# A change to a kernel

A Trainium2 kernel in Tile for eight cores. Each change is traced through the code before it is run; then its result is given, and at the end why.

## The inputs

From the reference program:

~~~python
kernel_name = 'mk_macaron_d1_jaxref_r4_d8c627'
~~~

The reference program's inputs, by name, type and shape, before any split over the cores:

~~~text
L0_attn_resid: bfloat16 [4, 1024, 512]
L0_attn_norm_w: bfloat16 [512]
L0_attn_W_skip: bfloat16 [512, 1024]
L0_attn_W_in: bfloat16 [512, 1024]
L0_attn_conv_w: bfloat16 [4, 1, 1024]
L0_attn_conv_b: bfloat16 [1024]
L0_attn_W_delta_1: bfloat16 [1024, 128]
L0_attn_W_delta_2: bfloat16 [128, 1024]
L0_attn_b_delta_2: bfloat16 [1024]
L0_attn_W_B: bfloat16 [1024, 16]
L0_attn_W_C: bfloat16 [1024, 16]
L0_attn_A_log: bfloat16 [1024, 16]
L0_attn_W_D: bfloat16 [1024]
L0_attn_W_out: bfloat16 [1024, 512]
L0_ffn_W_up: bfloat16 [2048, 512]
L0_ffn_W_gate: bfloat16 [2048, 512]
L0_ffn_W_down: bfloat16 [512, 2048]
~~~

## The kernel

This version passes the check below.

~~~python
import numpy as np
import concourse.bass as bass
from concourse import mybir
bf = mybir.dt.bfloat16
f32 = mybir.dt.float32
A = mybir.AluOpType
AF = mybir.ActivationFunctionType
AX = mybir.AxisListType
RG = [list(range(8))]
AB = ("core_a", "core_b")
ABH = ("core_a", "core_b", "hbm")
CHUNKS = [(0, 256), (256, 256), (512, 256), (768, 256)]
NE = 4
NS = 16
CLAG = 1
LAG = 4
START = 2
PRO = 0.5
AGW = 5
def input_shard_spec():
    return {
        "L0_attn_resid": (AB, None, None),
        "L0_attn_W_skip": (None, "hbm"),
        "L0_attn_W_in": (None, "hbm"),
        "L0_attn_conv_w": (None, None, "hbm"),
        "L0_attn_conv_b": ("hbm",),
        "L0_attn_W_delta_1": ("hbm", None),
        "L0_attn_W_delta_2": (None, "hbm"),
        "L0_attn_b_delta_2": ("hbm",),
        "L0_attn_W_B": ("hbm", None),
        "L0_attn_W_C": ("hbm", None),
        "L0_attn_A_log": ("hbm", None),
        "L0_attn_W_D": ("hbm",),
        "L0_attn_W_out": ("hbm", None),
        "L0_ffn_W_up": (ABH, None),
        "L0_ffn_W_gate": (ABH, None),
        "L0_ffn_W_down": (None, ABH),
    }
def kernel(tc, ins, outs):
    nc = tc.nc
    V, G, S, P = nc.vector, nc.gpsimd, nc.scalar, nc.tensor
    out = outs[0]
    sb = tc.sbuf_pool(name="const", bufs=1)
    with (
        tc.sbuf_pool(name="const", bufs=1) as cp,
        tc.sbuf_pool(name="work", bufs=2) as wp,
        tc.sbuf_pool(name="hp", bufs=3) as hp,
        tc.psum_pool(name="ps", bufs=4) as ps,
        tc.psum_pool(name="psb", bufs=3) as psb,
        tc.psum_pool(name="psy", bufs=1) as psy,
    ):
        def allgather(dst, src):
            with tc.collective(replica_groups=RG, shared_outs=[dst], sems=1) as cc:
                inc = cc.remote_dma_broadcast_einops(
                    dst, src, remote_sem=cc.sems[0], repeat="R p f -> S p R f")
                cc.wait_inc(cc.sems[0], inc, acquire=[dst])
        ta = wp.tile([128, 8, 512], bf, name="ta", tag="rv", bufs=2)
        tb = wp.tile([128, 8, 512], bf, name="tb", tag="rv", bufs=2)
        tq1 = wp.tile([128, 2048], bf, name="tq1", tag="dB", bufs=4)
        tq2 = wp.tile([128, 2048], bf, name="tq2", tag="dB", bufs=4)
        wu = ta[:, 0:2, :]
        wg = ta[:, 2:4, :]
        wd = ta[:, 4:6, :].rearrange("p a (b e) -> p (a b) e", e=256)
        junk = ta[:, 6:8, :].rearrange("p a d -> p (a d)")
        nc.sync.dma_start(out=wu, in_=ins["L0_ffn_W_up"].rearrange("(a p) d -> p a d", p=128))
        nc.scalar.dma_start(out=wg, in_=ins["L0_ffn_W_gate"].rearrange("(a p) d -> p a d", p=128))
        nc.sync.dma_start(out=wd, in_=ins["L0_ffn_W_down"].rearrange("(a p) e -> p a e", p=128))
        par_sp = nc.sync.partition_id() % 2
        xs = []
        resid = ins["L0_attn_resid"]
        for c, (st, L) in enumerate(CHUNKS):
            T = L // 2
            xc = cp.tile([128, 512], bf, name=f"x{c}")
            nc.sync.dma_start(
                out=xc[:], in_=resid[0, st:st + L, :].rearrange("(j t) d -> j t d", j=2)[bass.ds(par_sp, 1), :, :].rearrange("j t d -> (j t) d"))
            xs.append(xc)
        pb_v = (nc.vector.partition_id() // 2) * 2
        mate_v = pb_v + (nc.vector.partition_id() + 1) % 2
        mine_pe = (nc.tensor.partition_id() % 2) * 128
        other_pe = ((nc.tensor.partition_id() + 1) % 2) * 128
        ident = cp.tile([128, 128], bf, name="ident")
        idn = nc.inline_tensor(np.eye(128, dtype=np.float32))
        nc.gpsimd.dma_start(out=ident[:], in_=idn[:])
        ones = cp.tile([128, 128], f32, name="ones")
        G.memset(ones[:], 1.0)
        negh = cp.tile([128, 1], f32, name="negh")
        G.memset(negh[:], -0.5)
        stats = cp.tile([128, 3], f32, name="stats")
        V.tensor_reduce(out=stats[:, 0:1], in_=wu.rearrange("p a d -> p (a d)"), op=A.add, axis=AX.X, apply_absolute_value=True)
        S.activation(junk, wg.rearrange("p a d -> p (a d)"), AF.Abs, accum_out=stats[:, 1:2])
        V.tensor_reduce(out=stats[:, 2:3], in_=wd.rearrange("p a d -> p (a d)"), op=A.add, axis=AX.X, apply_absolute_value=True)
        stall = cp.tile([128, 8, 3], f32, name="stall")
        allgather(stall[:], stats[:])
        raws = []
        for iw, (w, na, nb) in enumerate(((wu, 2, 4), (wg, 2, 4), (wd, 4, 2))):
            pt = ps.tile([128, 1024], bf, name="pt", tag="w")
            for b_ in range(nb):
                for a_ in range(na):
                    k_ = b_ * na + a_ if iw == 2 else a_ * nb + b_
                    P.transpose(pt[:, k_ * 128:(k_ + 1) * 128], w[:, a_, b_ * 128:(b_ + 1) * 128], ident[:])
            raw = tb[:, iw * 2:iw * 2 + 2, :].rearrange("p a d -> p (a d)")
            S.copy(raw, pt[:])
            raws.append(raw)
        pst = ps.tile([128, 24], f32, name="pst", tag="w")
        P.matmul(pst[:], ones[:], stall[:].rearrange("p r k -> p (r k)"), start=True, stop=True)
        tot = cp.tile([128, 3], f32, name="tot")
        V.tensor_reduce(out=tot[:], in_=pst[:].rearrange("p (r k) -> p k r", k=3), op=A.add, axis=AX.X)
        scl = cp.tile([128, 3], f32, name="scl")
        V.tensor_scalar(out=scl[:], in0=tot[:], scalar1=1.0 / (2048 * 512), scalar2=1e-8, op0=A.mult, op1=A.add)
        thr = cp.tile([128, 3], f32, name="thr")
        V.tensor_scalar(out=thr[:], in0=scl[:], scalar1=0.5, scalar2=None, op0=A.mult)
        nthr = cp.tile([128, 3], f32, name="nthr")
        V.tensor_scalar(out=nthr[:], in0=scl[:], scalar1=-0.5, scalar2=None, op0=A.mult)
        fs = cp.tile([128, 1], f32, name="fs")
        V.tensor_scalar(out=fs[:], in0=scl[:, 0:1], scalar1=scl[:, 1:2], scalar2=0.25, op0=A.mult, op1=A.mult)
        V.tensor_scalar(out=fs[:], in0=fs[:], scalar1=scl[:, 2:3], scalar2=None, op0=A.mult)
        q1 = tq1[:]
        q2 = tq2[:, 0:1024]
        wq1 = cp.tile([128, 2, 8, 1024], bf, name="wq1")
        wq2 = cp.tile([128, 8, 1024], bf, name="wq2")
        def quant(dst, src, tmp, k):
            V.tensor_scalar(out=tmp, in0=src, scalar1=nthr[:, k:k + 1], scalar2=None, op0=A.is_lt)
            V.scalar_tensor_tensor(out=dst, in0=src, scalar=thr[:, k:k + 1], in1=tmp, op0=A.is_gt, op1=A.subtract)
        for a_ in range(2):
            for k in range(2):
                quant(q1[:, a_ * 1024 + k * 512:a_ * 1024 + (k + 1) * 512], raws[k][:, a_ * 512:(a_ + 1) * 512],
                      (junk, tq2[:, 1024:2048])[k][:, a_ * 512:(a_ + 1) * 512], k)
            allgather(wq1[:, a_, :, :], q1[:, a_ * 1024:(a_ + 1) * 1024])
        quant(q2, raws[2], tb[:, 6:8, :].rearrange("p a d -> p (a d)"), 2)
        allgather(wq2[:], q2)
        vt = cp.tile([128, 4, 8], f32, name="vt")
        win = cp.tile([128, 4, 512], bf, name="win")
        wsk = cp.tile([128, 4, 512], bf, name="wsk")
        w1 = cp.tile([128, 4, 128], bf, name="w1")
        w2 = cp.tile([128, 512], bf, name="w2")
        wbc = cp.tile([128, 4, 32], bf, name="wbc")
        alog = cp.tile([128, 4, 16], bf, name="alog")
        wout = cp.tile([128, 4, 512], bf, name="wout")
        cbm = cp.tile([128, 512], bf, name="cbm")
        A3 = cp.tile([128, 4, 16], f32, name="A3")
        dgw = cp.tile([128, 4, 4, 128], bf, name="dgw")
        dgD = cp.tile([128, 4, 128], bf, name="dgD")
        wD = cp.tile([128, 4], f32, name="wD")
        onesb = cp.tile([128, 1], bf, name="onesb")
        bcp = cp.tile([128, 2, 128], bf, name="bcp")
        NA = 4
        abuf = [cp.tile([128, 2, 256], f32, name=f"a{i}") for i in range(NA)]
        hst = cp.tile([128, 4, 16], bf, name="hst")
        sgu = cp.tile([128, 1], f32, name="sgu")
        V.tensor_scalar(out=sgu[:], in0=scl[:, 0:1], scalar1=0.5, scalar2=None, op0=A.mult)
        G.memset(cbm[:], 0.0)
        G.memset(onesb[:], 1.0)
        G.memset(bcp[:], 0.0)
        for at in abuf:
            G.memset(at[:], 0.0)
        vrow = wp.tile([8, 512], bf, name="vrow", tag="yg", bufs=2)
        nc.scalar.dma_start(out=vrow[0:4, :], in_=ins["L0_attn_conv_w"].rearrange("k o e -> k (o e)"))
        nc.scalar.dma_start(out=vrow[4:5, :], in_=ins["L0_attn_conv_b"][:].unsqueeze(0))
        nc.scalar.dma_start(out=vrow[5:6, :], in_=ins["L0_attn_b_delta_2"][:].unsqueeze(0))
        nc.scalar.dma_start(out=vrow[6:7, :], in_=ins["L0_attn_W_D"][:].unsqueeze(0))
        nc.scalar.dma_start(out=vrow[7:8, :], in_=ins["L0_attn_norm_w"][:].unsqueeze(0))
        nc.scalar.dma_start(out=cbm[0:1, :], in_=ins["L0_attn_conv_b"][:].unsqueeze(0))
        nc.scalar.dma_start(out=alog[:], in_=ins["L0_attn_A_log"].rearrange("(a p) e -> p a e", p=128))
        def diagonals():
            pv = ps.tile([128, 4, 8], bf, name="pv", tag="w")
            for a_ in range(4):
                P.transpose(pv[:, a_, :], vrow[:, a_ * 128:(a_ + 1) * 128], ident[0:8, 0:8])
            V.tensor_copy(vt[:], pv[:])
            S.activation(A3[:], alog[:], AF.Exp)
            V.tensor_scalar(out=wD[:], in0=vt[:, :, 6], scalar1=0.5, scalar2=None, op0=A.mult)
            for et in range(NE):
                for k in range(4):
                    V.tensor_scalar(out=dgw[:, et, k, :], in0=ident[:], scalar1=vt[:, et, k:k + 1], scalar2=None, op0=A.mult)
                V.tensor_scalar(out=dgD[:, et, :], in0=ident[:], scalar1=wD[:, et:et + 1], scalar2=None, op0=A.mult)
            V.tensor_scalar(out=A3[:], in0=A3[:], scalar1=-1.0, scalar2=None, op0=A.mult)
        def mixer_loads():
            nc.scalar.dma_start(out=win[:], in_=ins["L0_attn_W_in"].rearrange("(a p) e -> p a e", p=128))
            nc.scalar.dma_start(out=w1[:], in_=ins["L0_attn_W_delta_1"].rearrange("(a p) e -> p a e", p=128))
            nc.scalar.dma_start(out=wbc[:, :, 0:16], in_=ins["L0_attn_W_B"].rearrange("(a p) e -> p a e", p=128))
            nc.scalar.dma_start(out=wbc[:, :, 16:32], in_=ins["L0_attn_W_C"].rearrange("(a p) e -> p a e", p=128))
            nc.scalar.dma_start(out=wsk[:], in_=ins["L0_attn_W_skip"].rearrange("(a p) e -> p a e", p=128))
            nc.scalar.dma_start(out=w2[:], in_=ins["L0_attn_W_delta_2"][:, :])
            nc.scalar.dma_start(out=wout[:], in_=ins["L0_attn_W_out"].rearrange("(a p) e -> p a e", p=128))
        def mixer_scales():
            for a_ in range(4):
                V.tensor_scalar(out=win[:, a_, :], in0=win[:, a_, :], scalar1=vt[:, a_, 7:8], scalar2=None, op0=A.mult)
            G.tensor_scalar(out=w1[:], in0=w1[:], scalar1=0.5, scalar2=None, op0=A.mult)
            G.tensor_scalar(out=wbc[:, :, 0:16], in0=wbc[:, :, 0:16], scalar1=0.5, scalar2=None, op0=A.mult)
            G.tensor_scalar(out=wbc[:, :, 16:32], in0=wbc[:, :, 16:32], scalar1=0.25, scalar2=None, op0=A.mult)
            for a_ in range(4):
                V.tensor_scalar(out=wsk[:, a_, :], in0=wsk[:, a_, :], scalar1=vt[:, a_, 7:8], scalar2=None, op0=A.mult)
        def stats_of(x):
            bs = wp.tile([128, 6], f32, name="bs", tag="bs")
            V.bn_stats(bs[:], x)
            mv = wp.tile([128, 2], f32, name="mv", tag="mv")
            V.bn_aggr(mv[:], bs[:])
            r = wp.tile([128, 1], f32, name="r", tag="r")
            ve = wp.tile([128, 1], f32, name="ve", tag="ve")
            V.tensor_scalar(out=ve[:], in0=mv[:, 1:2], scalar1=1e-5, scalar2=None, op0=A.add)
            G.tensor_tensor(out=r[:], in0=ve[:], in1=negh[:], op=A.pow)
            return mv, r
        def transposed(xn, dst):
            pt = ps.tile([128, 4, 128], bf, name="ptx", tag="w")
            for k in range(4):
                P.transpose(pt[:, k, :], xn[:, k * 128:(k + 1) * 128], ident[:])
            yield
            S.copy(dst, pt[:].rearrange("p k t -> p (k t)"))
            yield
        def ffn(x, res, spare=False, early=False):
            xn = wp.tile([128, 512], bf, name="xn", tag="xn")
            mv, r = stats_of(x[:])
            yield
            V.tensor_scalar(out=xn[:], in0=x[:], scalar1=mv[:, 0:1], scalar2=r[:], op0=A.subtract, op1=A.mult)
            yield
            xT = wp.tile([128, 512], bf, name="xT", tag="xT")
            yield from transposed(xn, xT[:])
            if spare:
                hid = wp.tile([128, 16, 128], bf, name="hid", tag="cr", bufs=2)
            else:
                hid = wp.tile([128, 16, 128], bf, name="hid", tag="hid", bufs=1)
            def mm(g, off, pp):
                for i in range(4):
                    mt = g * 4 + i
                    for dk in range(4):
                        c0 = off + dk * 128
                        P.matmul(pp[:, i * 128:(i + 1) * 128], wq1[:, mt // 8, mt % 8, c0:c0 + 128], xT[:, dk * 128:(dk + 1) * 128], start=(dk == 0), stop=(dk == 3))
            def combine(g, th, pu, pg):
                vv = wp.tile([128, 512], bf, name="vv", tag="vv")
                V.scalar_tensor_tensor(out=vv[:], in0=th[:], scalar=1.0, in1=pu[:], op0=A.add, op1=A.mult)
                V.tensor_tensor(out=hid[:, g * 4:(g + 1) * 4, :].rearrange("p m t -> p (m t)"), in0=vv[:], in1=pg[:], op=A.mult)
            prev = None
            for g in range(4):
                if prev:
                    combine(*prev)
                    if early:
                        yield
                pu = ps.tile([128, 512], f32, name="pu", tag="w")
                mm(g, 0, pu)
                yield
                th = wp.tile([128, 512], bf, name="th", tag="th")
                S.activation(th[:], pu[:], AF.Tanh, scale=sgu[:])
                pg = ps.tile([128, 512], f32, name="pg", tag="w")
                mm(g, 512, pg)
                yield
                prev = (g, th, pu, pg)
            combine(*prev)
            pd = ps.tile([128, 512], f32, name="pd", tag="w")
            for mt in range(16):
                P.matmul(pd[:], hid[:, mt, :], wq2[:, mt % 8, (mt // 8) * 512:(mt // 8 + 1) * 512], start=(mt == 0), stop=(mt == 15))
                if mt % 4 == 3:
                    yield
            V.scalar_tensor_tensor(out=res[:], in0=pd[:], scalar=fs[:], in1=x[:], op0=A.mult, op1=A.add)
        state = {}
        def stA(c):
            st, L = CHUNKS[c]
            cs = state.setdefault(c, {})
            x1 = wp.tile([128, 512], f32, name="x1", tag="x1", bufs=4)
            yield from ffn(xs[c], x1, c == 1, c <= 1)
            ln = wp.tile([128, 512], bf, name="ln", tag="vv")
            mv, r1 = stats_of(x1[:])
            q_ = wp.tile([128, 2], f32, name="q_", tag="q_")
            G.tensor_tensor(out=q_[:, 0:1], in0=r1[:], in1=r1[:], op=A.mult)
            G.tensor_scalar(out=q_[:, 0:1], in0=q_[:, 0:1], scalar1=mv[:, 1:2], scalar2=1e-5, op0=A.mult, op1=A.add)
            G.tensor_tensor(out=q_[:, 1:2], in0=q_[:, 0:1], in1=negh[:], op=A.pow)
            yield
            V.tensor_scalar(out=ln[:], in0=x1[:], scalar1=mv[:, 0:1], scalar2=r1[:], op0=A.subtract, op1=A.mult)
            xr = wp.tile([128, 512], bf, name="xr", tag="xn")
            V.tensor_scalar(out=xr[:], in0=ln[:], scalar1=q_[:, 1:2], scalar2=None, op0=A.mult)
            G.tensor_tensor(out=x1[:], in0=x1[:], in1=ln[:], op=A.add)
            cs["xy"] = x1
            yield
            s1 = wp.tile([128, 512], bf, name="s1", tag="s1")
            yield from transposed(xr, s1[:])
            rv = wp.tile([128, 8, 512], bf, name="rv", tag="rv", bufs=2)
            allgather(rv[:], s1[:])
            for _ in range(AGW if c > 1 else 1):
                yield
            xp = wp.tile([128, 4, L + 4], bf, name="xp", tag="xp")
            if c == 0:
                V.memset(xp[:, :, 0:4], 0.0)
            else:
                V.tensor_copy(xp[:, :, 0:4], state[c - 1]["xp"][:, :, L:L + 4])
            cs["xp"] = xp
            V.tensor_copy(
                xp[:, :, 4:L + 4].rearrange("p k (j t) -> p j k t", j=2),
                rv[:, bass.ds(pb_v, 2), :].rearrange("p j (k t) -> p j k t", k=4))
            yield
        def stB(c):
            st, L = CHUNKS[c]
            cs = state[c]
            xp = cs["xp"]
            xi = wp.tile([128, 4, L], bf, name="xi", tag="xi")
            sk = wp.tile([128, 4, L], bf, name="sk", tag="sk")
            cs["sk"], cs["xi"] = sk, xi
            def silu2(dst, pp, name):
                fl = pp[:].rearrange("p a l -> p (a l)")
                th = wp.tile([128, 512], bf, name=name, tag="th")
                S.activation(th[:], fl, AF.Tanh, scale=0.5)
                yield
                V.scalar_tensor_tensor(out=dst.rearrange("p a l -> p (a l)"), in0=th[:], scalar=1.0, in1=fl, op0=A.add, op1=A.mult)
            def inproj(et):
                px = ps.tile([128, L + 4], f32, name="px", tag="w")
                for dk in range(4):
                    P.matmul(px[:], win[:, dk, et * 128:(et + 1) * 128], xp[:, dk, :], start=(dk == 0), stop=(dk == 3))
                return px
            def conv(et, pc, xe):
                o = pc[:, et % 2, :]
                P.matmul(o, cbm[:, et * 128:(et + 1) * 128], onesb[:].broadcast_to([128, L]), start=True, stop=False)
                for k in range(4):
                    P.matmul(o, dgw[:, et, k, :], xe[:, k + 1:k + 1 + L], start=False, stop=(k == 3))
            px, pend, pc = inproj(0), None, None
            yield
            for et in range(NE):
                xe = wp.tile([128, L + 4], bf, name="xe", tag="xe")
                S.copy(xe[:], px[:])
                if et + 1 < NE:
                    px = inproj(et + 1)
                yield
                if et % 2 == 0:
                    pc = ps.tile([128, 2, L], f32, name="pc", tag="w")
                conv(et, pc, xe)
                if et % 2 == 1:
                    yield
                    yield from silu2(xi[:, et - 1:et + 1, :], pc, "thc")
            yield
            s2 = wp.tile([128, 320], bf, name="s2", tag="s2")
            p1 = ps.tile([128, 320], f32, name="p1", tag="w")
            for et in range(NE):
                P.matmul(p1[:, 0:256], w1[:, et, :], xi[:, et, :], start=(et == 0), stop=(et == 3))
            for j in range(2):
                for et in range(NE):
                    P.matmul(p1[:, 256 + j * 32:288 + j * 32], xi[:, et, j * 128:(j + 1) * 128], wbc[:, et, :], start=(et == 0), stop=(et == 3))
            yield
            S.copy(s2[:], p1[:])
            r2v = wp.tile([128, 8, 320], bf, name="r2v", tag="rv", bufs=2)
            allgather(r2v[:], s2[:])
            for h2 in range(2):
                pk = ps.tile([128, 2, L], f32, name="pk", tag="w")
                for e2 in range(2):
                    et = h2 * 2 + e2
                    for dk in range(4):
                        P.matmul(pk[:, e2, :], wsk[:, dk, et * 128:(et + 1) * 128], xp[:, dk, 4:], start=(dk == 0), stop=(dk == 3))
                yield
                yield from silu2(sk[:, h2 * 2:h2 * 2 + 2, :], pk, "thk")
            yield
            d1 = wp.tile([128, 256], bf, name="d1", tag="d1")
            V.tensor_tensor(out=d1[:].unsqueeze(1), in0=r2v[:, bass.ds(pb_v, 1), 0:256], in1=r2v[:, bass.ds(pb_v + 1, 1), 0:256], op=A.add)
            V.tensor_tensor(out=bcp[:, :, 0:32].unsqueeze(1), in0=r2v[:, bass.ds(pb_v, 1), 256:320].rearrange("p r (j n) -> p r j n", j=2),
                            in1=r2v[:, bass.ds(pb_v + 1, 1), 256:320].rearrange("p r (j n) -> p r j n", j=2), op=A.add)
            yield
            pzs = []
            for h2 in range(2):
                pz = ps.tile([128, 2, L], f32, name="pz", tag="w")
                for e2 in range(2):
                    et = h2 * 2 + e2
                    P.matmul(pz[:, e2, :], w2[:, et * 128:(et + 1) * 128], d1[:], start=True, stop=True)
                pzs.append(pz)
            pct = ps.tile([16, 256], bf, name="pct", tag="w")
            for j in range(2):
                P.transpose(pct[:, j * 128:(j + 1) * 128], bcp[:, j, 16:32], ident[:])
            dB = [wp.tile([128, 16, 128], bf, name="dB", tag="dB", bufs=4) for _ in range(2)]
            cs["dB"] = dB
            def diag_b(j, n):
                if c == 0:
                    for m in range(n, n + 4):
                        V.tensor_scalar(out=dB[j][:, m, :], in0=ident[:], scalar1=bcp[:, j, m:m + 1], scalar2=None, op0=A.mult)
                else:
                    G.tensor_tensor(out=dB[j][:, n:n + 4, :], in0=ident[:].unsqueeze(1).broadcast_to([128, 4, 128]),
                                    in1=bcp[:, j, n:n + 4].unsqueeze(2).broadcast_to([128, 4, 128]), op=A.mult)
            diag_b(0, 0)
            diag_b(1, 0)
            yield
            ct = wp.tile([16, 256], bf, name="ct", tag="ct", bufs=1)
            S.copy(ct[:], pct[:])
            cd = nc.dram_tensor(f"c_rows{c}", [16, 256], bf)
            nc.sync.dma_start(out=cd[:, :], in_=ct[:])
            cr = wp.tile([128, 16, L], bf, name="cr", tag="cr", bufs=2)
            nc.sync.dma_start(out=cr[:], in_=cd[:, :].unsqueeze(0).broadcast_to([128, 16, L]))
            cs["cr"] = cr
            sa = wp.tile([128, 4, L], f32, name="sa", tag="sa", bufs=1)
            dl = wp.tile([128, 4, L], f32, name="dl", tag="dl")
            for et in range(NE):
                S.activation(dl[:, et, :], pzs[et // 2][:, et % 2, :], AF.Identity, bias=vt[:, et, 5:6])
            yield
            S.activation(sa[:], dl[:], AF.Abs)
            diag_b(0, 4)
            diag_b(1, 4)
            yield
            S.activation(sa[:], sa[:], AF.Exp, scale=-1.0)
            yield
            S.activation(sa[:], sa[:], AF.Ln, bias=1.0)
            yield
            diag_b(0, 8)
            diag_b(1, 8)
            yield
            V.scalar_tensor_tensor(out=dl[:], in0=dl[:], scalar=0.0, in1=sa[:], op0=A.max, op1=A.add)
            u = wp.tile([128, 4, L], bf, name="u", tag="u", bufs=1)
            V.tensor_tensor(out=u[:], in0=dl[:], in1=xi[:], op=A.mult)
            cs["dl"] = dl
            diag_b(0, 12)
            diag_b(1, 12)
            yield
            uT = wp.tile([128, 2, 512], bf, name="uT", tag="uT")
            pt = ps.tile([128, 2, 512], bf, name="ptu", tag="w")
            for j in range(2):
                for et in range(NE):
                    P.transpose(pt[:, j, et * 128:(et + 1) * 128], u[:, et, j * 128:(j + 1) * 128], ident[:])
            if c > 0:
                e0 = wp.tile([128, 4, 16], f32, name="e0", tag="e0", bufs=2)
                V.tensor_tensor(out=e0[:], in0=A3[:], in1=dl[:, :, 0:1].broadcast_to([128, 4, 16]), op=A.mult)
                cs["e0"] = e0
            yield
            S.copy(uT[:], pt[:])
            cs["uT"] = uT
            if c > 0:
                S.activation(e0[:], e0[:], AF.Exp)
            cs["ready"] = True
            yield
        NCH = len(CHUNKS)
        items = [(c, et, q, s) for c in range(NCH) for et in range(NE) for q in range(4) for s in range(2)]
        live = {}
        cur = {}
        def prep(i):
            c, et, q, s = items[i]
            L = CHUNKS[c][1]
            cs = state[c]
            if c > 0 and q == 0 and s == 0:
                v0 = wp.tile([128, 16], bf, name="v0", tag="v0")
                V.tensor_tensor(out=v0[:], in0=cs["e0"][:, et, :], in1=hst[:, et, :], op=A.mult)
                cs["v0"] = v0
            n0 = q * 4 + s * 2
            ub = psb.tile([128, 2, L], f32, name="ub", tag="ub")
            for j in range(2):
                P.matmul(ub[:, :, j * 128:(j + 1) * 128], cs["uT"][:, j, et * 128:(et + 1) * 128], cs["dB"][j][:, n0:n0 + 2, :], start=True, stop=(j == 1 or c == 0))
                if j == 0 and c > 0:
                    P.matmul(ub[:, :, 0:1], ident[:], cs["v0"][:, n0:n0 + 2].unsqueeze(2), start=False, stop=True)
            at = abuf[i % NA]
            for k in range(2):
                S.activation(at[:, k, 1:L], cs["dl"][:, et, 1:L], AF.Exp, scale=A3[:, et, n0 + k:n0 + k + 1])
            live[i] = (at, ub)
        def accum(i):
            c, et, q, s = items[i]
            cs = state[c]
            L = CHUNKS[c][1]
            if q == 0 and s == 0:
                cs["py"] = psy.tile([128, L], f32, name="py", tag="y")
                P.matmul(cs["py"][:], dgD[:, et, :], cs["xi"][:, et, :], start=True, stop=False)
            hc = live.pop(("hc", i))
            for k in range(2):
                P.matmul(cs["py"][:], ident[:], hc[:, k, :], start=False, stop=(q == 3 and s == 1 and k == 1))
        def gate(i):
            c, et, q, s = items[i]
            cs = state[c]
            if et == 0:
                cs["yg"] = wp.tile([128, 4, CHUNKS[c][1]], bf, name="yg", tag="yg", bufs=2)
            V.tensor_tensor(out=cs["yg"][:, et, :], in0=cs["py"][:], in1=cs["sk"][:, et, :], op=A.mult)
            if et == NE - 1:
                cs["gated"] = True
        def scan(i):
            c, et, q, s = items[i]
            cs = state[c]
            L = CHUNKS[c][1]
            at, ub = live.pop(i)
            h = hp.tile([128, 2, L], bf, name="h", tag="h", bufs=6)
            V.tensor_tensor_scan(h[:].rearrange("p n l -> p (n l)"), at[:].rearrange("p n l -> p (n l)"),
                                 ub[:].rearrange("p n l -> p (n l)"), 0.0, op0=A.mult, op1=A.add)
            live["h", i] = h
        def cmul(i):
            c, et, q, s = items[i]
            cs = state[c]
            L = CHUNKS[c][1]
            h = live.pop(("h", i))
            n0 = q * 4 + s * 2
            if c < NCH - 1:
                S.copy(hst[:, et, n0:n0 + 2].unsqueeze(2), h[:, :, L - 1:L])
            hc = hp.tile([128, 2, L], bf, name="hc", tag="hc", bufs=6)
            G.tensor_tensor(out=hc[:], in0=h[:], in1=cs["cr"][:, n0:n0 + 2, :], op=A.mult)
            live["hc", i] = hc
        def post(c):
            st, L = CHUNKS[c]
            cs = state[c]
            while "gated" not in cs:
                yield
            yg = cs["yg"]
            po = []
            for off in (other_pe, mine_pe):
                po.append(ps.tile([128, 512], f32, name="po", tag="w"))
                for et in range(NE):
                    P.matmul(po[-1][:], yg[:, et, bass.ds(off, 128)], wout[:, et, :], start=(et == 0), stop=(et == 3))
                yield
                if len(po) == 1:
                    s3 = wp.tile([128, 512], bf, name="s3", tag="s3", bufs=1)
                    S.activation(s3[:], po[0][:], AF.Copy, scale=0.5)
                    r3 = wp.tile([128, 8, 512], bf, name="r3", tag="rv", bufs=2)
                    allgather(r3[:], s3[:])
            x2 = cs["xy"]
            V.scalar_tensor_tensor(out=x2[:], in0=po[1][:], scalar=0.5, in1=x2[:], op0=A.mult, op1=A.add)
            for _ in range(AGW):
                yield
            V.tensor_tensor(out=x2[:].unsqueeze(1), in0=x2[:].unsqueeze(1), in1=r3[:, bass.ds(mate_v, 1), :], op=A.add)
            o = wp.tile([128, 512], bf, name="o", tag="o", bufs=1)
            yield from ffn(x2, o)
            r4 = wp.tile([128, 8, 512], bf, name="r4", tag="rv", bufs=2)
            allgather(r4[:], o[:])
            for b in range(4):
                nc.sync.dma_start(out=out[b, st:st + L, :].rearrange("(j t) d -> t j d", j=2), in_=r4[:, 2 * b:2 * b + 2, :])
            yield
        done = object()
        def run(*gs):
            gs = list(gs)
            while gs:
                gs = [g for g in gs if next(g, done) is not done]
        def then(*gs):
            for g in gs:
                yield from g
        E = mybir.EngineType
        with tc.manual_schedule(engines={E.PE, E.Activation, E.DVE}):
            a0, a1 = stA(0), stA(1)
            def adv(g, k):
                for _ in range(k):
                    next(g, None)
            adv(a0, 4)
            adv(a1, 4)
            diagonals()
            adv(a0, 6)
            adv(a1, 6)
            mixer_loads()
            adv(a0, 5)
            adv(a1, 2)
            adv(a0, 4)
            adv(a1, 1)
            adv(a0, 1)
            mixer_scales()
            adv(a1, 3)
            run(a0, a1)
            sideB = stB(0)
            sideF = then(stA(2), stA(3), *[post(c) for c in range(NCH - 1)])
            acc = 0
            while "ready" not in state[0]:
                next(sideB)
                acc += PRO
                if acc >= 1:
                    acc -= 1
                    next(sideF)
            sideB = then(*[stB(c) for c in range(1, NCH)])
            prep(0)
            prep(1)
            PER = 2 * 4 * NE
            n = len(items)
            for i in range(n + LAG + 2):
                if i < n:
                    c = items[i][0]
                    if i % PER == PER - 2 and c + 1 < NCH:
                        while "ready" not in state[c + 1]:
                            next(sideB)
                    if i + 2 < n:
                        prep(i + 2)
                    scan(i)
                k = i - CLAG
                if 0 <= k < n:
                    cmul(k)
                k = i - LAG - 1
                if 0 <= k < n and items[k][2:] == (3, 1):
                    gate(k)
                k = i - LAG
                if 0 <= k < n:
                    accum(k)
                if i % PER >= START:
                    next(sideB, None)
                next(sideF, None)
            run(sideF)
            run(post(NCH - 1))
~~~

## The check

Each version is built for the chip and then run in the instruction-level simulator with its race detector on. The run must end, and the outputs must be finite and agree with the reference within bounds. A version can fail by a data race, a semaphore race, a deadlock, NaN or inf, wrong values, a read of memory that it has not written, or a refusal by the build. The simulator fills memory that was never written with NaN and refuses most reads of bytes that still belong to an earlier tile. Tile gives a tile its slot at its first write; tiles of one tag take their slots in the order in which the code first writes them, while other ready work may be reordered; a deadlock over slots is found when the kernel is built.

## Change 1, to the kernel above

~~~diff
--- before.py
+++ after.py
@@ -269,7 +269,7 @@
             G.tensor_tensor(out=x1[:], in0=x1[:], in1=ln[:], op=A.add)
             cs["xy"] = x1
             yield
-            s1 = wp.tile([128, 512], bf, name="s1", tag="s1")
+            s1 = wp.tile([128, 512], bf, name="s1", tag="s1", bufs=1)
             yield from transposed(xr, s1[:])
             rv = wp.tile([128, 8, 512], bf, name="rv", tag="rv", bufs=2)
             allgather(rv[:], s1[:])
@@ -332,7 +332,7 @@
                     P.matmul(p1[:, 256 + j * 32:288 + j * 32], xi[:, et, j * 128:(j + 1) * 128], wbc[:, et, :], start=(et == 0), stop=(et == 3))
             yield
             S.copy(s2[:], p1[:])
-            r2v = wp.tile([128, 8, 320], bf, name="r2v", tag="rv", bufs=2)
+            r2v = wp.tile([128, 8, 320], bf, name="r2v", tag="r2v", bufs=1)
             allgather(r2v[:], s2[:])
             for h2 in range(2):
                 pk = ps.tile([128, 2, L], f32, name="pk", tag="w")
@@ -377,23 +377,16 @@
             cr = wp.tile([128, 16, L], bf, name="cr", tag="cr", bufs=2)
             nc.sync.dma_start(out=cr[:], in_=cd[:, :].unsqueeze(0).broadcast_to([128, 16, L]))
             cs["cr"] = cr
-            sa = wp.tile([128, 4, L], f32, name="sa", tag="sa", bufs=1)
             dl = wp.tile([128, 4, L], f32, name="dl", tag="dl")
-            for et in range(NE):
-                S.activation(dl[:, et, :], pzs[et // 2][:, et % 2, :], AF.Identity, bias=vt[:, et, 5:6])
-            yield
-            S.activation(sa[:], dl[:], AF.Abs)
             diag_b(0, 4)
             diag_b(1, 4)
             yield
-            S.activation(sa[:], sa[:], AF.Exp, scale=-1.0)
-            yield
-            S.activation(sa[:], sa[:], AF.Ln, bias=1.0)
+            for et in range(NE):
+                S.activation(dl[:, et, :], pzs[et // 2][:, et % 2, :], AF.Softplus, bias=vt[:, et, 5:6])
             yield
             diag_b(0, 8)
             diag_b(1, 8)
             yield
-            V.scalar_tensor_tensor(out=dl[:], in0=dl[:], scalar=0.0, in1=sa[:], op0=A.max, op1=A.add)
             u = wp.tile([128, 4, L], bf, name="u", tag="u", bufs=1)
             V.tensor_tensor(out=u[:], in0=dl[:], in1=xi[:], op=A.mult)
             cs["dl"] = dl
~~~

### Trace

1. The diff, hunk by hunk.
 - stA: `s1` (tag "s1", `[128, 512]` bf16, 1024 B per partition) goes from the pool's 2 slots to `bufs=1`.
 - stB: `r2v` (`[128, 8, 320]` bf16, 5120 B) leaves tag "rv" (2 slots) for its own tag "r2v" with one slot.
 - stB: tile `sa` (`[128, 4, L]` f32, 4096 B) goes, with its Abs, Exp and Ln activations and the VectorE max/add into `dl`.
 - stB: the Identity activations from `pzs` into `dl` become `AF.Softplus`, one yield later. `diag_b(0, 4)` and `diag_b(1, 4)` move up one yield, and two yields disappear.

2. Space. Freed: 1024 B from "s1" and 4096 B from "sa", 5120 B together. Added: "r2v" at 8 * 320 * 2 = 5120 B. The "rv" tag keeps its 8192 B slots, because `rv`, `r3` and `r4` are that size. The net is 0 bytes, and all the sizes are whole multiples of 32 B, so SBUF still fits.

3. `s1` with one slot in the prologue. Can a1's `S.copy(dst, ...)` be written before a0's allgather of `s1` has been traced? Counting yields in stA for c <= 1: the ffn takes 4 up to the end of `transposed`, then 2 + 3 + 3 + 3 for the groups and 4 for `pd`, which makes 19. Yield 20 follows the `q_` work, 21 follows `xr`, 22 the PE transposes, 23 the copy. The allgather is traced on the way to 24.
 The `adv` calls give a0 4 + 6 + 5 + 4 + 1 = 20 and a1 4 + 6 + 2 + 1 + 3 = 16. `run(a0, a1)` then takes a0 to 21, 22, 23, 24 while a1 goes to 17, 18, 19, 20. a1's copy comes at 23, three rounds after a0's allgather. The order is proper.

4. Can ScalarE, blocked at a1's copy, hold up the send that would release the slot? The send of a0's `s1` needs a0's copy and a place for `rv` on every core. That place is a "rv" slot held by `ta` or `tb`, whose uses (among them the transposes, `S.copy(raw, ...)` and the quant calls) stand long before the copies. Nothing that the send needs stands after a1's copy on ScalarE, so no cycle forms. stA(2) and stA(3) run one after the other in `then`, each with its allgather before the next copy. The cost is only a possible wait.

5. `r2v` with one slot. Its writes are the allgather of `s2`, its readers the two VectorE adds into `d1` and `bcp`. stB(0) runs until "ready", and stB(1), stB(2), stB(3) follow in sequence, so chunk c's adds always stand before chunk c+1's allgather. The slot's next first write waits for those two reads. A fast peer writing early into a slower core's slot is the same kind of reuse that "rv" has, and `shared_outs=[dst]` names the new tile too. The slices `0:256` and `256:320` cover the 320 columns as before.

6. The "rv" order without `r2v`. The tag now takes `ta`, `tb`, `rv`, `r3`, `r4`. `rv` is read by the copy into `xp`, `r3` by the add into `x2`, `r4` by the output DMAs. Each reader depends on work that precedes a later tile's first write. Removing one claimant removes waits only.

7. PSUM tag "w", 4 slots. `pz0` and `pz1` now live one yield longer. Can PE block on a fifth tile that only a later Softplus frees, with that Softplus stuck behind PE? Take the main loop, trip t: sideB writes `pz0`, `pz1`, `pct`; sideF may hold `pu`. That fills 4. sideF then does the Tanh and wants `pg`.
 Trip t+1: ScalarE runs prep's Exps, which need earlier scans only, and cmul's copy of an earlier `h`, then `S.copy(ct[:], pct[:])`. This frees `pct`'s slot, and `pg` takes it. sideF's combine reads `pu` and `pg` and frees both. Trip t+2: Softplus frees `pz0` and `pz1`.

8. The tighter case: sideF holds `pu` and `pg` when sideB comes. Then `pz0`, `pz1` fill the slots and `pct` waits for the combine. That combine stands on VectorE at sideF's step of the same trip, its inputs are already computed on PE, and the VectorE `diag_b` before it (c == 0) reads `bcp`, not `pct`. It completes, `pct` and the next `pu` get slots, and step 7 repeats. Preps queued behind a blocked PE matmul feed scans two trips later, while Softplus needs none of them. No deadlock.

9. The shift of `diag_b(*, 4)`. It writes `dB[j][:, 4:8, :]` from `bcp` and `ident`, neither touched by the removed block. All four calls 0, 4, 8, 12 remain before `cs["ready"] = True`.

10. Who writes `dl` before its first read? The four Softplus calls fill `dl[:, et, :]` for et 0 to 3, all L columns, then a yield. `V.tensor_tensor(out=u[:], in0=dl[:], ...)` follows two yields later, then `e0` and prep's Exps. No read of `sa` remains.

11. Values. The old form is max(z, 0) + ln(1 + exp(-|z|)) with z = `pz` + bias, which is softplus(z). The new form is softplus(scale * in + bias) with scale 1 and the same bias `vt[:, et, 5:6]`. The two agree mathematically, with float32 output. `dl` stays positive, so Exp with `A3` negative stays at most 1.

12. Operands. ScalarE reads PSUM float32 and writes SBUF float32 with a [128, 1] pointer bias, which is the removed Identity's operand form.
 Is the function itself available? The Trainium skill's page on ScalarE activation LUTs names Relu, Gelu, Silu, Exp, Ln and others and ends its list openly, so it neither names Softplus nor excludes it. The same page warns that a function missing from the active set gives wrong, smooth results, and says that a compiler pass normally inserts the load. Whether a shipped set holds Softplus is not in the printed lines. This stays open as the main risk; a missing function would surface as a refusal.

13. Weighing. Slots, order, space and coverage all close. The riskiest new access is Softplus reading `pz0` and `pz1` one yield later; `S.copy(ct[:], pct[:])` closes it by freeing a "w" slot in between. No printed line shows a fault, so the forecast is a pass, with real doubt over the function's availability and a refusal as the likeliest alternative.

Verdict before the run: it passes the check (chance of passing: 52 in 100).

### Result

The version deadlocked.

~~~text
concourse.bass_interp.DeadlockException: Deadlock detected!
Tile xi_2419 (needed by I-2617, InstTensorScalarPtr from kernel.py::300) is waiting for a slot of tag 'xi' (without tag= or offset=, a tile's tag is its name) of pool 'work' (bufs=2); all of that tag's slots are held by xi_1149, xi_1807.
Tile th_2666 (needed by I-2667, InstActivation from kernel.py::241) is waiting for a slot of tag 'th' (without tag= or offset=, a tile's tag is its name) of pool 'work' (bufs=2); all of that tag's slots are held by th_2585, thc_2583.
Tile pc_2658 (needed by I-2659, InstMatmult from kernel.py::308) is waiting for a slot of tag 'w' of pool 'ps' (bufs=4); all of that tag's slots are held by pc_2500, pg_2587, pu_2553, pu_2628.
If the tiles on a line above must be live at the same time, raise bufs= for their tag or give some of them another tag.
Core 0, ins I-2626, InstTensorScalarPtr from kernel.py::229 deadlocked waiting for instruction I-2617, InstTensorScalarPtr from kernel.py::300 to start in instruction I-2626
Core 0, ins I-2627, InstTensorTensor from kernel.py::230 deadlocked waiting for instruction I-2626, InstTensorScalarPtr from kernel.py::229 to complete in instruction I-2627
Core 0, ins I-2652, InstTensorScalarPtr from kernel.py::458 deadlocked waiting for instruction I-2627, InstTensorTensor from kernel.py::230 to start in instruction I-2652
Core 0, ins I-2660, InstMatmult from kernel.py::310 deadlocked waiting for instruction I-2659, InstMatmult from kernel.py::308 to start in instruction I-2660
Core 0, ins I-2661, InstMatmult from kernel.py::310 deadlocked waiting for instruction I-2660, InstMatmult from kernel.py::310 to start in instruction I-2661
Core 0, ins I-2662, InstMatmult from kernel.py::310 deadlocked waiting for instruction I-2661, InstMatmult from kernel.py::310 to start in instruction I-2662
Core 0, ins I-2669, InstMatmult from kernel.py::226 deadlocked waiting for instruction I-2659, InstMatmult from kernel.py::308 to start in instruction I-2669
[cut]
~~~

## Trying a fix

The message has `xi_2419` waiting for `xi_1149` and `xi_1807`. The numbers fit chunks 3, 1 and 2. The failing `stB` reaches 24 yields per chunk instead of 26, since the change removes two beside the Abs, Exp and Ln. In the main loop sideB steps on trips 2 to 31 and 34 to 63. The first `xi` write follows the fifth yield, so chunk 3's is step 2 * 24 + 6 = 54, at trip 57. Chunk 1's `xi` is last read by `accum(56)` at trip 60. That matmul's `py` needs `gate(55)`, also trip 60, on VectorE behind the blocked write (I-2617). With 26 yields the write is step 58, trip 61. The other waits shown follow, like `combine` (I-2626) behind I-2617; the list is cut. The repair must restore two yields; that realigns every chunk at once, while a third `xi` slot would leave `sk` and others early.

~~~diff
--- before.py
+++ after.py
@@ -385,4 +385,6 @@
                 S.activation(dl[:, et, :], pzs[et // 2][:, et % 2, :], AF.Softplus, bias=vt[:, et, 5:6])
             yield
+            yield
+            yield
             diag_b(0, 8)
             diag_b(1, 8)
~~~

Two yields after the Softplus loop bring `stB` back to 26, so chunk 3 first writes `xi` at trip 61, after the last read of chunk 1's tile at trip 60. `diag_b(0, 8)` and all later work regain their old steps, and no byte is added. `pz` still lives one step longer, but `ct` frees a "w" slot between. The main remaining risk is Softplus itself, whose availability and values this deadlock may have hidden. Chance of passing: 66 in 100.

The patched version passed the check.

The run confirms that two more yields let the build order every tile and that Softplus, `s1` and `r2v` pass in the simulator; the patched version was not run on a chip. The patch cures the fault and gives up the shorter `stB`. "The repair must restore two yields" is too strong: with two `xi` slots and VectorE kept in the written order, it has to put chunk 3's first `xi` write behind `gate(55)` in the code, for which trip 60 itself would do, since sideB steps after `gate` in a trip. Chunk 3's first `sk` write, at trip 67 in the failing version, must likewise, with two `sk` slots, come behind `gate(63)` at trip 68. Yields are one way.

## Why change 1 failed

The rule comes from the check's text: a tile gets its slot at its first write, here only once an earlier holder is released. `tc.manual_schedule` keeps PE, Activation and DVE in the written order, so a release that needs work written behind the write on the same engine cannot come first; here the read on PE needs `gate(55)` on VectorE. Before the change, the write at trip 61 came one trip after the read in `accum(56)` at trip 60.

On a chip. The build stops while the instructions are being ordered, so no program exists and nothing reaches a chip.

The trace in hindsight. Step 1 recorded that "two yields disappear", but no step carried this into the main loop. Steps 7 and 8 followed only "w" slots around one `stB`, and no step visited tag "xi", whose tile lives until `accum` of the last `et`.

Step 5 stated that the chunks "follow in sequence" without asking when each starts. Step 8's "No deadlock" was reached without asking whether VectorE was held by an earlier write, and it does not hold for the version as a whole. Step 13's "Slots, order, space and coverage all close" and "No printed line shows a fault" are false for the same reason.

The doubt in step 12 over Softplus was not the fault: the patched version keeps those activations. The counts in steps 2 and 3 (0 bytes net, 20 and 16 yields) are right.

To carry over. When the number of yields changes in a chained generator that is interleaved with a fixed loop, recount the trip of each first write over all chunks, and compare it with the trip of the last read of the tile whose slot it takes, and within one trip with the order of the code, long-lived tiles such as xi first.
